# A change to a kernel

A Trainium2 kernel in Tile for eight cores. Each change is traced through the code before it is run; then its result is given, and at the end why.

## The inputs

From the reference program:

~~~python
kernel_name = 'mk_seq_preln_d1_jaxref_r8_404764'
~~~

The reference program's inputs, by name, type and shape, before any split over the cores:

~~~text
L0_attn_hidden_states: bfloat16 [2, 2048, 128]
L0_attn_rel_pos: bfloat16 [1]
L0_attn_Wq: bfloat16 [128, 128]
L0_attn_Wk: bfloat16 [128, 128]
L0_attn_Wv: bfloat16 [128, 128]
L0_attn_Wo: bfloat16 [128, 128]
L0_ffn_Wg: bfloat16 [128, 8]
L0_ffn_W1: bfloat16 [8, 128, 256]
L0_ffn_W2: bfloat16 [8, 256, 128]
~~~

## The kernel

This version passes the check below.

~~~python
import numpy as np
import ml_dtypes
import concourse.bass as bass
from concourse import mybir
from concourse.masks import make_identity
N_HEADS = 8
SEG = 512
NT = 4
EPS = 1e-5
A = mybir.AluOpType
F = mybir.ActivationFunctionType
AX = mybir.AxisListType
BF = mybir.dt.bfloat16
FP = mybir.dt.float32
def input_shard_spec():
    return {"L0_attn_hidden_states": ("core_a", ("core_b", "hbm"), None)}
def _tables():
    gamma = 1.0 - np.exp2(-5.0 - np.arange(N_HEADS, dtype=np.float64))
    i = np.arange(64)
    diff = i[None, :] - i[:, None]
    amask = np.zeros((2, 64, 4, 64))
    for g in range(4):
        for par in range(2):
            amask[par, :, g, :] = np.where(diff >= 0, 0.25 * gamma[2 * g + par] ** np.maximum(diff, 0), 0.0)
    gh = np.repeat(gamma, 16)
    t = np.arange(SEG)
    kdec = gh[None, None, :] ** (-(128 * np.arange(NT)[None, :, None] + np.arange(128)[:, None, None] + 1.0))
    qdec = 0.25 * gh[:, None] ** (t[None, :] + 1.0)
    par_row = (np.arange(128) // 16) % 2
    smask = (par_row[:, None] == (np.arange(32) // 16)[None, :]).astype(np.float64)
    kt_ = np.concatenate([kdec.reshape(128, -1), smask], axis=1)
    qt_ = np.concatenate([qdec, amask.reshape(128, -1)], axis=1)
    coef = np.zeros((8, 128, 8, 128))
    for p in range(8):
        for r in range(8):
            if r // 4 == p // 4 and r < p:
                coef[p, np.arange(128), r, np.arange(128)] = gh ** (SEG * (p - r))
    return [a.astype(ml_dtypes.bfloat16) for a in (kt_, qt_, coef.reshape(8, 128, 1024))]
def kernel(tc, ins, outs):
    nc = tc.nc
    E = mybir.EngineType
    with tc.sbuf_pool(name="sb", bufs=1) as sb, tc.psum_pool(name="ps", bufs=2) as ps, tc.manual_schedule(
            engines={E.PE, E.DVE, E.Activation, E.Pool, E.SP}):
        allst = sb.tile([128, 8, 32], BF, name="allst")
        ev = [sb.tile([128, 8, 256], BF, name=f"ev{h}") for h in range(2)]
        with tc.collective(replica_groups=[list(range(8))], shared_outs=[allst[:], ev[0][:], ev[1][:]], sems=3) as cc:
            _body(tc, nc, ins, outs[0], sb, ps, cc, allst, ev)
def _body(tc, nc, ins, out, sb, ps, cc, allst, ev):
    x = ins["L0_attn_hidden_states"]
    kt_np, qt_np, ct_np = _tables()
    ktab = nc.inline_tensor(kt_np)
    qtab = nc.inline_tensor(qt_np)
    ctab = nc.inline_tensor(ct_np)
    V, S, G, T = nc.vector, nc.scalar, nc.gpsimd, nc.tensor
    if True:
        def bank(tag, dt=FP):
            return ps.tile([128, 512], dt, name="bank" + tag, tag=tag, bufs=4 if tag == "A" else 2)
        xb = sb.tile([128, NT, 128], BF, name="xb")
        nc.sync.dma_start(out=xb[:], in_=x[0].rearrange("(n p) d -> p n d", p=128))
        wr = sb.tile([128, 3, 128], BF, name="wr")
        nc.sync.dma_start(out=wr[:, 0, :], in_=ins["L0_attn_Wk"][:, :])
        nc.sync.dma_start(out=wr[:, 1, :], in_=ins["L0_attn_Wv"][:, :])
        kta = sb.tile([128, 544], BF, name="kta")
        nc.sync.dma_start(out=kta[:], in_=ktab[:, :])
        kdec = kta[:, 0:512]
        smask = kta[:, 512:544]
        nc.sync.dma_start(out=wr[:, 2, :], in_=ins["L0_attn_Wq"][:, :])
        wo = sb.tile([128, 128], BF, name="wo")
        nc.sync.dma_start(out=wo[:], in_=ins["L0_attn_Wo"][:, :])
        wg = sb.tile([128, 8], BF, name="wg")
        nc.sync.dma_start(out=wg[:], in_=ins["L0_ffn_Wg"][:, :])
        qta = sb.tile([128, 768], BF, name="qta")
        nc.sync.dma_start(out=qta[:], in_=qtab[:, :])
        qdec = qta[:, 0:512]
        amask = qta[:, 512:768].rearrange("p (g c) -> p g c", g=4)
        w1 = sb.tile([128, 8, 128, 2], BF, name="w1")
        w2 = sb.tile([128, 8, 2, 128], BF, name="w2")
        nc.sync.dma_start(out=w1[:].rearrange("p e q k -> p e (q k)"), in_=ins["L0_ffn_W1"].rearrange("e d h -> d e h"))
        w2f = w2[:].rearrange("p e k d -> p e (k d)")
        w2d = ins["L0_ffn_W2"].rearrange("e (p k) d -> p e (k d)", k=2)
        for z in range(2):
            nc.sync.dma_start(out=w2f[:, 4 * z:4 * z + 4, :], in_=w2d[:, 4 * z:4 * z + 4, :])
        pid = nc.sync.partition_id()
        diag = sb.tile([128, 8, 128], BF, name="diag")
        nc.sync.dma_start(out=diag[:].rearrange("p r m -> p (r m)"),
                          in_=ctab[bass.ds(pid, 1), :, :].rearrange("o p r -> p (o r)"))
        xp = sb.tile([128, 2, 256], BF, name="xp")
        nc.sync.dma_start(out=xp[:], in_=x[0].rearrange("(h p k) d -> p h (k d)", h=2, k=2))
        S.preload_act_table_set("natural_log_exp_and_others")
        idb = sb.tile([128, 128], BF, name="idb")
        make_identity(nc, idb[:])
        ones = sb.tile([128, 1], BF, name="ones")
        G.memset(ones[:], 1.0 / 128)
        epsc = sb.tile([128, 1], FP, name="epsc")
        G.memset(epsc[:], EPS)
        vd = sb.tile([128, 8, 128], BF, name="vd")
        zt = sb.tile([128, 512], BF, name="zt")
        V.memset(zt[:], 0.0)
        V.memset(vd[:], 0.0)
        cmat = sb.tile([128, 128], BF, name="cmat")
        V.tensor_scalar(cmat[:], idb[:], -1.0 / 128, None, op0=A.add)
        wke = sb.tile([128, 2, 128], BF, name="wke")
        G.memset(wke[:], 0.0)
        def warm(n, cols=512):
            wbk = bank("B")
            for _ in range(n):
                T.matmul(wbk[:, 0:cols], zt[:, 0:128], zt[:, 0:cols], start=True, stop=True)
        warm(6)
        st = sb.tile([128, NT, 6], FP, name="st")
        mv = sb.tile([128, NT, 2], FP, name="mv")
        lnv = sb.tile([128, NT], FP, name="lnv")
        rs1 = sb.tile([128, NT], FP, name="rs1")
        xn = sb.tile([128, NT, 128], BF, name="xn")
        xt = sb.tile([128, 512], BF, name="xt")
        xr = sb.tile([128, 512], BF, name="xr")
        for par in range(2):
            G.tensor_copy(wke[:, par, :].rearrange("p (g r e) -> p g r e", g=4, r=2)[:, :, par, :],
                          wr[:, 0, :].rearrange("p (g r e) -> p g r e", g=4, r=2)[:, :, par, :])
        xrp = bank("B", BF)
        for n in range(NT):
            T.transpose(xrp[:, n * 128:(n + 1) * 128], xb[:, n, :], idb[:])
        warm(1)
        for h in range(2):
            hs = slice(2 * h, 2 * h + 2)
            for n in (2 * h, 2 * h + 1):
                V.bn_stats(st[:, n, :], xb[:, n, :])
            for n in (2 * h, 2 * h + 1):
                V.bn_aggr(mv[:, n, :], st[:, n, :])
            S.activation(lnv[:, hs], mv[:, hs, 1], F.Ln, bias=epsc[:])
            S.activation(rs1[:, hs], lnv[:, hs], F.Exp, scale=-0.5)
        S.copy(xr[:], xrp[:, 0:512])
        kd = sb.tile([128, NT, 128], BF, name="kd")
        vn = sb.tile([128, NT, 128], BF, name="vn")
        gw = bank("A")
        gwt = bank("A", BF)
        xtp = [bank("A", BF), bank("A", BF)]
        for h in range(2):
            for k in range(2):
                n = 2 * h + k
                V.tensor_scalar(xn[:, n, :], xb[:, n, :], mv[:, n, 0:1], rs1[:, n:n + 1], op0=A.subtract, op1=A.mult)
        kb = [bank("C"), bank("B")]
        vb = [bank("C"), bank("B")]
        def xnt(h):
            for k in range(2):
                T.transpose(xtp[h][:, k * 128:(k + 1) * 128], xn[:, 2 * h + k, :], idb[:])
            S.copy(xt[:, 256 * h:256 * h + 256], xtp[h][:, 0:256])
        def kv(h):
            for k in range(2):
                ns = slice(h * 256 + k * 128, h * 256 + k * 128 + 128)
                T.matmul(kb[h][:, k * 128:k * 128 + 128], xt[:, ns], wr[:, 0, :], start=True, stop=True)
            for k in range(2):
                ns = slice(h * 256 + k * 128, h * 256 + k * 128 + 128)
                T.matmul(vb[h][:, k * 128:k * 128 + 128], xt[:, ns], wr[:, 1, :], start=True, stop=True)
            hs = slice(2 * h, 2 * h + 2)
            V.tensor_tensor(kd[:, hs, :].rearrange("p n d -> p (n d)"), kb[h][:, 0:256], kdec[:, 256 * h:256 * h + 256], op=A.mult)
            S.copy(vn[:, hs, :].rearrange("p n d -> p (n d)"), vb[h][:, 0:256])
        wgx = sb.tile([128, 16], BF, name="wgx")
        wgo = sb.tile([128, 16], BF, name="wgo")
        wot = sb.tile([128, 128], BF, name="wot")
        wsum = sb.tile([128, 1], FP, name="wsum")
        wob = sb.tile([128, 1], BF, name="wob")
        T.matmul(gw[:, 0:8], cmat[:], wg[:], start=True, stop=True)
        T.transpose(gwt[:, 0:128], wo[:], idb[:])
        V.tensor_reduce(wsum[:], wo[:], axis=AX.X, op=A.add)
        V.tensor_scalar(wob[:], wsum[:], -1.0 / 128, None, op0=A.mult)
        xnt(0)
        xnt(1)
        kv(0)
        kv(1)
        S.copy(wgx[:, 0:8], gw[:, 0:8])
        kt2 = sb.tile([128, 8, 2, 64], BF, name="kt2")
        ktb = []
        for par in range(2):
            ktb.append(bank("A"))
            T.matmul(ktb[par][:], wke[:, par, :], xt[:], start=True, stop=True)
        qtb = bank("A")
        T.matmul(qtb[:], wr[:, 2, :], xt[:], start=True, stop=True)
        q = sb.tile([128, 512], BF, name="q")
        S.copy(kt2[:, :, 0, :], ktb[0][:].rearrange("p (c j) -> p c j", c=8))
        V.tensor_copy(kt2[:, :, 1, :], ktb[1][:].rearrange("p (c j) -> p c j", c=8))
        S.copy(q[:], qtb[:])
        S.copy(wot[:], gwt[:, 0:128])
        V.tensor_tensor(wgx[:, 8:16], gw[:, 0:8], wgx[:, 0:8], op=A.subtract)
        for cp in range(2):
            rows = slice(64, 128)
            src = slice(64 * cp, 64 * cp + 64)
            G.tensor_copy(vd[rows].rearrange("p (n c) (g r e) -> p n c g r e", c=2, g=4, r=2)[:, :, cp, :, 1, :],
                          vn[src].rearrange("p n (g r e) -> p n g r e", g=4, r=2)[:, :, :, 1, :])
        qd = sb.tile([128, 512], BF, name="qd")
        G.tensor_tensor(qd[:], q[:], qdec, op=A.mult)
        cgs = [slice(32 * g, 32 * g + 32) for g in range(4)]
        s4 = bank("C")
        for n in range(NT):
            for g in range(4):
                T.matmul(s4[cgs[g], 0:32], kd[:, n, cgs[g]], vn[:, n, cgs[g]], start=(n == 0), stop=(n == NT - 1),
                         tile_position=(0, 32 * g))
        lst = sb.tile([128, 32], BF, name="lst")
        V.tensor_tensor(lst[:], s4[:, 0:32], smask, op=A.mult)
        inc0 = cc.remote_dma_broadcast_einops(allst[:], lst[:], remote_sem=cc.sems[0], repeat="R p f -> S p R f")
        cc.wait_inc(cc.sems[0], inc0, acquire=[allst[:]])
        tb = bank("C")
        for n in range(3):
            for g in range(4):
                T.matmul(tb[cgs[g], n * 32:n * 32 + 32], kd[:, n, cgs[g]], vn[:, n, cgs[g]], start=True, stop=True,
                         tile_position=(0, 32 * g))
        for n in range(NT):
            for g in range(4):
                T.matmul(tb[cgs[g], 96 + n * 32:128 + n * 32], kd[0:64, n, cgs[g]], vn[0:64, n, cgs[g]], start=True,
                         stop=True, tile_position=(0, 32 * g))
        ssb = sb.tile([128, 7, 32], BF, name="ssb")
        V.tensor_tensor(ssb[:], tb[:, 0:224].rearrange("p (m c) -> p m c", m=7),
                        smask.unsqueeze(1).to_broadcast([128, 7, 32]), op=A.mult)
        gw2 = bank("A")
        ab = [bank("A") for _ in range(4)]
        att = sb.tile([128, 4, 8, 64], BF, name="att")
        raw = sb.tile([128, 2, 8, 64], BF, name="raw")
        am = [amask[:, g, :].unsqueeze(1).to_broadcast([128, 8, 64]) for g in range(4)]
        for g in range(4):
            for c in range(8):
                T.matmul(ab[g][:, c * 64:c * 64 + 64], kt2[cgs[g], c, :, :].rearrange("p a j -> p (a j)"),
                         q[cgs[g], c * 64:c * 64 + 64], start=True, stop=True, tile_position=(32 * g, 0))
            if g == 1:
                T.matmul(gw2[:, 0:8], wot[:], wgx[:, 0:8], start=True, stop=False)
                T.matmul(gw2[:, 0:8], wot[:], wgx[:, 8:16], start=False, stop=True)
        for g in range(2):
            V.tensor_tensor(att[:, g], ab[g][:].rearrange("p (c i) -> p c i", c=8), am[g], op=A.mult)
        for cp in range(2):
            rows = slice(0, 64)
            src = slice(64 * cp, 64 * cp + 64)
            S.copy(vd[rows].rearrange("p (n c) (g r e) -> p n c g r e", c=2, g=4, r=2)[:, :, cp, :, 0, :],
                   vn[src].rearrange("p n (g r e) -> p n g r e", g=4, r=2)[:, :, :, 0, :])
        for g in range(2):
            S.copy(raw[:, g].rearrange("p c i -> p (c i)"), ab[2 + g][:])
        S.copy(wgo[:, 0:8], gw2[:, 0:8])
        for g in range(2, 4):
            V.tensor_tensor(att[:, g], raw[:, g - 2], am[g], op=A.mult)
        V.tensor_tensor(wgo[:, 8:16], gw2[:, 0:8], wgo[:, 0:8], op=A.subtract)
        gb = bank("C")
        x2p = [bank("A"), bank("A")]
        for n in range(NT):
            h, k = n // 2, n % 2
            T.matmul(gb[:, n * 16:n * 16 + 16], xr[:, h * 256 + k:h * 256 + 256:2], wgx[:], start=(n == 0), stop=False)
        for h in range(2):
            T.matmul(x2p[h][:, 0:256], cmat[:], xr[:, 256 * h:256 * h + 256], start=True, stop=False)
        warm(2)
        ob = [bank("B"), bank("B")]
        def av(g):
            for c in range(8):
                T.matmul(ob[c // 4][cgs[g], (c % 4) * 64:(c % 4) * 64 + 64], vd[:, c, cgs[g]], att[:, g, c, :],
                         start=(c % 4 == 0), stop=False, tile_position=(0, 32 * g))
        def inter(gs, w, lo, hi, last=False):
            h = lo // 256
            for g in gs:
                T.matmul(ob[h][cgs[g], lo - 256 * h:hi - 256 * h], w[cgs[g], :], qd[cgs[g], lo:hi], start=False, stop=last,
                         tile_position=(32 * g, 32 * g))
        def inter_states(gs):
            inter(gs, ssb[:, 0, :], 128, 256)
            for n in range(2):
                inter(gs, ssb[:, n, :], 256, 512)
            inter(gs, ssb[:, 2, :], 384, 512)
            for n in range(NT):
                inter(gs, ssb[:, 3 + n, :], n * 128 + 64, n * 128 + 128)
        av(0)
        av(1)
        inter_states((0, 1))
        av(2)
        sip = bank("A")
        for r in range(8):
            T.matmul(sip[:, 0:32], diag[:, r, :], allst[:, r, :], start=(r == 0), stop=(r == 7))
        sin = sb.tile([128, 32], BF, name="sin")
        V.tensor_copy(sin[:], sip[:, 0:32])
        av(3)
        inter_states((2, 3))
        for h in range(2):
            inter(range(4), sin[:], 256 * h, 256 * h + 256, last=True)
        o = sb.tile([128, 512], BF, name="o")
        S.copy(o[:, 0:256], ob[0][:, 0:256])
        V.tensor_copy(o[:, 256:512], ob[1][:, 0:256])
        x2b = sb.tile([128, 2, 256], BF, name="x2b")
        x2q = sb.tile([128, 2, 256], BF, name="x2q")
        for h in range(2):
            hs = slice(256 * h, 256 * h + 256)
            T.matmul(x2p[h][:, 0:256], wo[:], o[:, hs], start=False, stop=False)
            T.matmul(x2p[h][:, 0:256], wob[:, 0:1].to_broadcast([128, 128]), o[:, hs], start=False, stop=True)
            S.copy(x2b[:, h, :], x2p[h][:, 0:256])
        for n in range(NT):
            h, k = n // 2, n % 2
            T.matmul(gb[:, n * 16:n * 16 + 16], o[:, h * 256 + k:h * 256 + 256:2], wgo[:], start=False, stop=(n == NT - 1))
        ops = bank("C")
        yb3 = [bank("B"), bank("B"), bank("C")]
        cw = sb.tile([128, 2, 8, 2], FP, name="cw")
        t4 = [128, NT]
        t48 = [128, NT, 8]
        def tl(shape, name):
            return sb.tile(shape, FP, name=name)
        l2, g2, r22, den, rd = [tl(t4, "g" + str(i)) for i in range(5)]
        lg, zc, zs, mx, ex, sel, selw, selu, ew, exu = [tl(t48, "h" + str(i)) for i in range(10)]
        def bc(a):
            return a.unsqueeze(2).to_broadcast(t48)
        def gate():
            V.tensor_reduce(lg[:], gb[:, 0:64].rearrange("p (n l e) -> p n e l", n=NT, l=2), axis=AX.X, op=A.add)
            V.tensor_tensor(x2q[:, 0, :], x2b[:, 0, :], x2b[:, 0, :], op=A.mult)
            V.max(mx[:, 0, :], lg[:, 0, :])
            V.max(mx[:, 1, :], lg[:, 1, :])
            V.tensor_tensor(x2q[:, 1, :], x2b[:, 1, :], x2b[:, 1, :], op=A.mult)
            V.max(mx[:, 2, :], lg[:, 2, :])
            V.max(mx[:, 3, :], lg[:, 3, :])
            V.tensor_tensor(zc[:], lg[:], bc(mx[:, :, 0]), op=A.subtract)
            V.tensor_tensor(sel[:], lg[:], bc(mx[:, :, 1]), op=A.is_ge)
            V.tensor_scalar(selw[:], sel[:], 1e-8, None, op0=A.add)
            yield
            for n in range(NT):
                h, k = n // 2, n % 2
                T.matmul(gb[:, 64 + n:65 + n], x2q[:, h, k:256:2], ones[:], start=True, stop=True)
            S.activation(l2[:], gb[:, 64:68], F.Ln, bias=epsc[:])
            S.activation(g2[:], l2[:], F.Exp, scale=-0.5)
            S.activation(r22[:], l2[:], F.Exp, scale=-1.0)
            yield
            V.tensor_tensor(zs[:], zc[:], bc(g2[:]), op=A.mult)
            V.tensor_tensor(selu[:], sel[:], bc(r22[:]), op=A.mult)
            S.activation(ex[:], zs[:], F.Exp)
            yield
            V.tensor_tensor(ew[:], ex[:], selw[:], op=A.mult)
            V.tensor_tensor(exu[:], ex[:], selu[:], op=A.mult)
            V.tensor_reduce(den[:], ew[:], axis=AX.X, op=A.add)
            V.reciprocal(rd[:], den[:])
            V.tensor_tensor(cw[:].rearrange("p h e k -> p h k e"),
                            exu[:].rearrange("p (h k) e -> p h k e", h=2),
                            rd[:].rearrange("p (h k) -> p h k", h=2).unsqueeze(3).to_broadcast([128, 2, 2, 8]), op=A.mult)
            yield
        steps = [(h, e) for h in range(2) for e in range(8)]
        rsq = {}
        ybs = {}
        ycs = {}
        def s_w1(s):
            h, e = steps[s]
            hb = bank("A")
            for k in range(2):
                T.matmul(hb[:, k * 256:k * 256 + 256], w1[:, e, :, k], x2b[:, h, :], start=True, stop=True)
            r = sb.tile([128, 512], BF, name="r", tag="r", bufs=8)
            S.activation(r[:], hb[:], F.Relu)
            rsq[s] = r
        def s_sq(s):
            r2 = sb.tile([128, 512], BF, name="r2", tag="r2", bufs=8)
            eng = G if s in POOL_SQ else V
            eng.tensor_tensor(r2[:], rsq[s][:], rsq[s][:], op=A.mult)
            rsq[s] = r2
        def s_w2(s):
            h, e = steps[s]
            if e % 2 == 0:
                ybs[s // 2] = yb3[s // 2 % 3]
            yb = ybs[s // 2]
            for k in range(2):
                c0 = ((e % 2) * 2 + k) * 128
                for hh in range(2):
                    T.matmul(yb[:, c0:c0 + 128], rsq[s][:, hh * 256 + k:hh * 256 + 256:2], w2[:, e, hh, :],
                             start=(hh == 0), stop=(hh == 1))
        def s_yc(s):
            h, e = steps[s]
            yb = ybs[s // 2]
            if e % 2 == 1:
                yc = sb.tile([128, 4, 128], BF, name="yc", tag="yc", bufs=2)
                V.tensor_tensor(yc[:], yb[:].rearrange("p (a d) -> p a d", a=4),
                                cw[:, h, e - 1:e + 1, :].rearrange("p e k -> p (e k)").unsqueeze(2).to_broadcast([128, 4, 128]), op=A.mult)
                ycs[s // 2] = yc
        def s_sum(p):
            h, ep = p // 4, p % 4
            for de in range(2):
                T.matmul(ops[:, h * 256:h * 256 + 256], idb[:], ycs[p][:, 2 * de:2 * de + 2, :].rearrange("p a d -> p (a d)"),
                         start=False, stop=(ep == 3 and de == 1))
        def s_attn(h):
            for k in range(2):
                n = 2 * h + k
                T.matmul(ops[:, h * 256 + k * 128:h * 256 + k * 128 + 128], o[:, h * 256 + k:h * 256 + 256:2], wo[:], start=(k == 0), stop=False)
        def s_fin(h):
            fin = sb.tile([128, 256], BF, name=f"fin{h}")
            V.tensor_tensor(fin[:], ops[:, h * 256:h * 256 + 256], xp[:, h, :], op=A.add)
            inc = cc.remote_dma_broadcast_einops(ev[h][:], fin[:], remote_sem=cc.sems[1 + h],
                                                 repeat="R p f -> S p R f")
            cc.wait_inc(cc.sems[1 + h], inc, acquire=[ev[h][:]])
            od = out.rearrange("b (s h p k) d -> h p (b s) (k d)", s=4, h=2, k=2)
            for z in range(2):
                nc.sync.dma_start(out=od[h, :, 4 * z:4 * z + 4, :], in_=ev[h][:, 4 * z:4 * z + 4, :])
        POOL_SQ = (2, 4, 6, 8, 10, 12, 14)
        gt = gate()
        for t in range(22):
            if t < 16:
                s_w1(t)
            if t == 0:
                next(gt)
                s_attn(0)
            if t == 1:
                next(gt)
            if 4 <= t and t % 2 == 1 and t - 4 < 16:
                s_yc(t - 4)
            if 0 <= t - 1 < 16:
                s_sq(t - 1)
            if t in (1, 2, 3):
                next(gt, None)
            if 0 <= t - 3 < 16:
                s_w2(t - 3)
            if t >= 7 and t % 2 == 1:
                p = (t - 7) // 2
                if p == 4:
                    s_attn(1)
                s_sum(p)
                if p % 4 == 3:
                    s_fin(p // 4)
~~~

## The check

Each version is built for the chip and then run in the instruction-level simulator with its race detector on. The run must end, and the outputs must be finite and agree with the reference within bounds. A version can fail by a data race, a semaphore race, a deadlock, NaN or inf, wrong values, a read of memory that it has not written, or a refusal by the build. The simulator fills memory that was never written with NaN and refuses most reads of bytes that still belong to an earlier tile. Tile gives a tile its slot at its first write; tiles of one tag take their slots in the order in which the code first writes them, while other ready work may be reordered; a deadlock over slots is found when the kernel is built. The race detector takes semaphore waits and drains, with what follows from them, as order. Queue order serves between TensorE's matmuls and transposes, except in the row-tile case below; on another engine it does not order a compute instruction's write after an earlier compute instruction's read, whatever the distance. It also counts as data races, when nothing orders them, two engines on one PSUM bank and 32-partition quadrant, reads included; two matmuls from different row tiles of one tiling mode into one bank and quadrant; and two Pool instructions in which different Q7 cores both read or both write the same 16 partitions, the cores being counted from each operand's start partition. A wait on an engine's compute instruction covers its earlier compute instructions. Most reads of SBUF or PSUM bytes last written under another tensor's name are refused, padding included.

## Change 1, to the kernel above

~~~diff
--- before.py
+++ after.py
@@ -56,7 +56,9 @@
         def bank(tag, dt=FP):
             return ps.tile([128, 512], dt, name="bank" + tag, tag=tag, bufs=4 if tag == "A" else 2)
         xb = sb.tile([128, NT, 128], BF, name="xb")
-        nc.sync.dma_start(out=xb[:], in_=x[0].rearrange("(n p) d -> p n d", p=128))
+        xd = x[0].rearrange("(n p) d -> p n d", p=128)
+        nc.sync.dma_start(out=xb[:, 0:2, :], in_=xd[:, 0:2, :])
+        nc.scalar.dma_start(out=xb[:, 2:4, :], in_=xd[:, 2:4, :])
         wr = sb.tile([128, 3, 128], BF, name="wr")
         nc.sync.dma_start(out=wr[:, 0, :], in_=ins["L0_attn_Wk"][:, :])
         nc.sync.dma_start(out=wr[:, 1, :], in_=ins["L0_attn_Wv"][:, :])
@@ -89,6 +91,9 @@
         S.preload_act_table_set("natural_log_exp_and_others")
         idb = sb.tile([128, 128], BF, name="idb")
         make_identity(nc, idb[:])
+        idr = sb.tile([128, 2], BF, name="idr")
+        with nc.allow_low_precision(reason="sums of zeros and one 1"):
+            V.tensor_reduce(idr[:], idb[:].rearrange("p (g z) -> p z g", g=4)[:, 0:2, :], axis=AX.X, op=A.add)
         ones = sb.tile([128, 1], BF, name="ones")
         G.memset(ones[:], 1.0 / 128)
         epsc = sb.tile([128, 1], FP, name="epsc")
@@ -163,11 +168,13 @@
         T.transpose(gwt[:, 0:128], wo[:], idb[:])
         V.tensor_reduce(wsum[:], wo[:], axis=AX.X, op=A.add)
         V.tensor_scalar(wob[:], wsum[:], -1.0 / 128, None, op0=A.mult)
+        S.copy(wgx[:, 0:8], gw[:, 0:8])
+        V.tensor_tensor(wgx[:, 8:16], gw[:, 0:8], wgx[:, 0:8], op=A.subtract)
+        S.copy(wot[:], gwt[:, 0:128])
         xnt(0)
         xnt(1)
         kv(0)
         kv(1)
-        S.copy(wgx[:, 0:8], gw[:, 0:8])
         kt2 = sb.tile([128, 8, 2, 64], BF, name="kt2")
         ktb = []
         for par in range(2):
@@ -179,8 +186,6 @@
         S.copy(kt2[:, :, 0, :], ktb[0][:].rearrange("p (c j) -> p c j", c=8))
         V.tensor_copy(kt2[:, :, 1, :], ktb[1][:].rearrange("p (c j) -> p c j", c=8))
         S.copy(q[:], qtb[:])
-        S.copy(wot[:], gwt[:, 0:128])
-        V.tensor_tensor(wgx[:, 8:16], gw[:, 0:8], wgx[:, 0:8], op=A.subtract)
         for cp in range(2):
             rows = slice(64, 128)
             src = slice(64 * cp, 64 * cp + 64)
@@ -211,6 +216,8 @@
         V.tensor_tensor(ssb[:], tb[:, 0:224].rearrange("p (m c) -> p m c", m=7),
                         smask.unsqueeze(1).to_broadcast([128, 7, 32]), op=A.mult)
         gw2 = bank("A")
+        T.matmul(gw2[:, 0:8], wot[:], wgx[:, 0:8], start=True, stop=False)
+        T.matmul(gw2[:, 0:8], wot[:], wgx[:, 8:16], start=False, stop=True)
         ab = [bank("A") for _ in range(4)]
         att = sb.tile([128, 4, 8, 64], BF, name="att")
         raw = sb.tile([128, 2, 8, 64], BF, name="raw")
@@ -219,11 +226,10 @@
             for c in range(8):
                 T.matmul(ab[g][:, c * 64:c * 64 + 64], kt2[cgs[g], c, :, :].rearrange("p a j -> p (a j)"),
                          q[cgs[g], c * 64:c * 64 + 64], start=True, stop=True, tile_position=(32 * g, 0))
-            if g == 1:
-                T.matmul(gw2[:, 0:8], wot[:], wgx[:, 0:8], start=True, stop=False)
-                T.matmul(gw2[:, 0:8], wot[:], wgx[:, 8:16], start=False, stop=True)
+        V.tensor_tensor(wgo[:, 8:16], gw2[:, 0:8], wgo[:, 0:8], op=A.subtract)
         for g in range(2):
             V.tensor_tensor(att[:, g], ab[g][:].rearrange("p (c i) -> p c i", c=8), am[g], op=A.mult)
+        S.copy(wgo[:, 0:8], gw2[:, 0:8])
         for cp in range(2):
             rows = slice(0, 64)
             src = slice(64 * cp, 64 * cp + 64)
@@ -231,18 +237,8 @@
                    vn[src].rearrange("p n (g r e) -> p n g r e", g=4, r=2)[:, :, :, 0, :])
         for g in range(2):
             S.copy(raw[:, g].rearrange("p c i -> p (c i)"), ab[2 + g][:])
-        S.copy(wgo[:, 0:8], gw2[:, 0:8])
         for g in range(2, 4):
             V.tensor_tensor(att[:, g], raw[:, g - 2], am[g], op=A.mult)
-        V.tensor_tensor(wgo[:, 8:16], gw2[:, 0:8], wgo[:, 0:8], op=A.subtract)
-        gb = bank("C")
-        x2p = [bank("A"), bank("A")]
-        for n in range(NT):
-            h, k = n // 2, n % 2
-            T.matmul(gb[:, n * 16:n * 16 + 16], xr[:, h * 256 + k:h * 256 + 256:2], wgx[:], start=(n == 0), stop=False)
-        for h in range(2):
-            T.matmul(x2p[h][:, 0:256], cmat[:], xr[:, 256 * h:256 * h + 256], start=True, stop=False)
-        warm(2)
         ob = [bank("B"), bank("B")]
         def av(g):
             for c in range(8):
@@ -263,6 +259,13 @@
         av(0)
         av(1)
         inter_states((0, 1))
+        gb = bank("C")
+        x2p = [bank("A"), bank("A")]
+        for n in range(NT):
+            h, k = n // 2, n % 2
+            T.matmul(gb[:, n * 16:n * 16 + 16], xr[:, h * 256 + k:h * 256 + 256:2], wgx[:], start=(n == 0), stop=False)
+        for h in range(2):
+            T.matmul(x2p[h][:, 0:256], cmat[:], xr[:, 256 * h:256 * h + 256], start=True, stop=False)
         av(2)
         sip = bank("A")
         for r in range(8):
@@ -297,6 +300,13 @@
         lg, zc, zs, mx, ex, sel, selw, selu, ew, exu = [tl(t48, "h" + str(i)) for i in range(10)]
         def bc(a):
             return a.unsqueeze(2).to_broadcast(t48)
+        scx = sb.tile([128, 2, 4, 32], BF, name="scx")
+        G.memset(scx[:], 0.0)
+        one2 = sb.tile([128, 2, 128], BF, name="one2")
+        G.tensor_copy(one2[:].rearrange("p j m -> p (j m)"), idr[:, 0:2].unsqueeze(2).to_broadcast([128, 2, 128]))
+        hx, sh = [sb.tile([128, 2, 8], FP, name="hx" + str(i)) for i in range(2)]
+        lnd, rsd, srd = [sb.tile([128, 2], FP, name="rd" + str(i)) for i in range(3)]
+        sct = sb.tile([128, 256], BF, name="sct")
         def gate():
             V.tensor_reduce(lg[:], gb[:, 0:64].rearrange("p (n l e) -> p n e l", n=NT, l=2), axis=AX.X, op=A.add)
             V.tensor_tensor(x2q[:, 0, :], x2b[:, 0, :], x2b[:, 0, :], op=A.mult)
@@ -318,25 +328,47 @@
             yield
             V.tensor_tensor(zs[:], zc[:], bc(g2[:]), op=A.mult)
             V.tensor_tensor(selu[:], sel[:], bc(r22[:]), op=A.mult)
+            yield
             S.activation(ex[:], zs[:], F.Exp)
+            S.activation(hx[:], zs[:, 2:4, :], F.Exp, scale=0.5)
             yield
             V.tensor_tensor(ew[:], ex[:], selw[:], op=A.mult)
             V.tensor_tensor(exu[:], ex[:], selu[:], op=A.mult)
             V.tensor_reduce(den[:], ew[:], axis=AX.X, op=A.add)
+            V.tensor_tensor(sh[:], hx[:], sel[:, 2:4, :], op=A.mult)
             V.reciprocal(rd[:], den[:])
             V.tensor_tensor(cw[:].rearrange("p h e k -> p h k e"),
                             exu[:].rearrange("p (h k) e -> p h k e", h=2),
                             rd[:].rearrange("p (h k) -> p h k", h=2).unsqueeze(3).to_broadcast([128, 2, 2, 8]), op=A.mult)
             yield
-        steps = [(h, e) for h in range(2) for e in range(8)]
+            S.activation(lnd[:], den[:, 2:4], F.Ln)
+            S.activation(rsd[:], lnd[:], F.Exp, scale=-0.5)
+            yield
+            V.tensor_tensor(srd[:], rsd[:], g2[:, 2:4], op=A.mult)
+            V.tensor_tensor(scx[:, :, :, 0:2], sh[:].rearrange("p k (g j) -> p k g j", j=2),
+                            srd[:].unsqueeze(2).unsqueeze(3).to_broadcast([128, 2, 4, 2]), op=A.mult)
+            yield
+            b = bank("A")
+            for k in range(2):
+                T.matmul(b[:, k:256:2], scx[:, k].rearrange("p g z -> p (g z)"), idb[:], start=True, stop=True)
+            S.copy(sct[:], b[:, 0:256])
+            yield
         rsq = {}
         ybs = {}
         ycs = {}
+        x2c = sb.tile([128, 8, 256], BF, name="x2c")
+        def s_x2c(g):
+            b = bank("A")
+            for j in range(2):
+                T.matmul(b[:, j * 256:j * 256 + 256], one2[cgs[g], j, :], sct[cgs[g], :], start=True, stop=True,
+                         tile_position=(32 * g, 0))
+            V.tensor_tensor(x2c[:, 2 * g:2 * g + 2, :], b[:].rearrange("p (j t) -> p j t", j=2),
+                            x2b[:, 1, :].unsqueeze(1).to_broadcast([128, 2, 256]), op=A.mult)
         def s_w1(s):
-            h, e = steps[s]
+            h, e = s // 8, s % 8
             hb = bank("A")
             for k in range(2):
-                T.matmul(hb[:, k * 256:k * 256 + 256], w1[:, e, :, k], x2b[:, h, :], start=True, stop=True)
+                T.matmul(hb[:, k * 256:k * 256 + 256], w1[:, e, :, k], x2c[:, e, :] if h else x2b[:, 0, :], start=True, stop=True)
             r = sb.tile([128, 512], BF, name="r", tag="r", bufs=8)
             S.activation(r[:], hb[:], F.Relu)
             rsq[s] = r
@@ -346,32 +378,29 @@
             eng.tensor_tensor(r2[:], rsq[s][:], rsq[s][:], op=A.mult)
             rsq[s] = r2
         def s_w2(s):
-            h, e = steps[s]
-            if e % 2 == 0:
-                ybs[s // 2] = yb3[s // 2 % 3]
-            yb = ybs[s // 2]
-            for k in range(2):
-                c0 = ((e % 2) * 2 + k) * 128
+            h, e = s // 8, s % 8
+            for k in range(2):
+                if h == 0:
+                    c0 = ((e % 2) * 2 + k) * 128
+                    dst = yb3[s // 2 % 3][:, c0:c0 + 128]
+                else:
+                    dst = ops[:, 256 + k * 128:384 + k * 128]
                 for hh in range(2):
-                    T.matmul(yb[:, c0:c0 + 128], rsq[s][:, hh * 256 + k:hh * 256 + 256:2], w2[:, e, hh, :],
-                             start=(hh == 0), stop=(hh == 1))
-        def s_yc(s):
-            h, e = steps[s]
-            yb = ybs[s // 2]
-            if e % 2 == 1:
-                yc = sb.tile([128, 4, 128], BF, name="yc", tag="yc", bufs=2)
-                V.tensor_tensor(yc[:], yb[:].rearrange("p (a d) -> p a d", a=4),
-                                cw[:, h, e - 1:e + 1, :].rearrange("p e k -> p (e k)").unsqueeze(2).to_broadcast([128, 4, 128]), op=A.mult)
-                ycs[s // 2] = yc
+                    T.matmul(dst, rsq[s][:, hh * 256 + k:hh * 256 + 256:2], w2[:, e, hh, :],
+                             start=(h == 0 and hh == 0), stop=(hh == 1 and (h == 0 or (e == 7 and k == 1))))
+        def s_yc(p):
+            yc = sb.tile([128, 4, 128], BF, name="yc", tag="yc", bufs=2)
+            V.tensor_tensor(yc[:], yb3[p % 3][:].rearrange("p (a d) -> p a d", a=4),
+                            cw[:, 0, 2 * p:2 * p + 2, :].rearrange("p e k -> p (e k)").unsqueeze(2).to_broadcast([128, 4, 128]), op=A.mult)
+            ycs[p] = yc
         def s_sum(p):
-            h, ep = p // 4, p % 4
             for de in range(2):
-                T.matmul(ops[:, h * 256:h * 256 + 256], idb[:], ycs[p][:, 2 * de:2 * de + 2, :].rearrange("p a d -> p (a d)"),
-                         start=False, stop=(ep == 3 and de == 1))
+                T.matmul(ops[:, 0:256], idb[:], ycs[p][:, 2 * de:2 * de + 2, :].rearrange("p a d -> p (a d)"),
+                         start=False, stop=(p == 3 and de == 1))
         def s_attn(h):
             for k in range(2):
-                n = 2 * h + k
-                T.matmul(ops[:, h * 256 + k * 128:h * 256 + k * 128 + 128], o[:, h * 256 + k:h * 256 + 256:2], wo[:], start=(k == 0), stop=False)
+                T.matmul(ops[:, h * 256 + k * 128:h * 256 + k * 128 + 128], o[:, h * 256 + k:h * 256 + 256:2], wo[:],
+                         start=(k == 0), stop=False)
         def s_fin(h):
             fin = sb.tile([128, 256], BF, name=f"fin{h}")
             V.tensor_tensor(fin[:], ops[:, h * 256:h * 256 + 256], xp[:, h, :], op=A.add)
@@ -381,9 +410,11 @@
             od = out.rearrange("b (s h p k) d -> h p (b s) (k d)", s=4, h=2, k=2)
             for z in range(2):
                 nc.sync.dma_start(out=od[h, :, 4 * z:4 * z + 4, :], in_=ev[h][:, 4 * z:4 * z + 4, :])
-        POOL_SQ = (2, 4, 6, 8, 10, 12, 14)
+        POOL_SQ = (3, 5, 7, 9, 11, 13)
         gt = gate()
-        for t in range(22):
+        for t in range(20):
+            if 8 <= t < 16 and t % 2 == 0:
+                s_x2c((t - 8) // 2)
             if t < 16:
                 s_w1(t)
             if t == 0:
@@ -391,18 +422,26 @@
                 s_attn(0)
             if t == 1:
                 next(gt)
-            if 4 <= t and t % 2 == 1 and t - 4 < 16:
-                s_yc(t - 4)
+            if t in (5, 7, 9, 11):
+                s_yc((t - 5) // 2)
             if 0 <= t - 1 < 16:
                 s_sq(t - 1)
-            if t in (1, 2, 3):
-                next(gt, None)
+            if t == 1:
+                next(gt)
+            if t in (2, 3, 4, 5, 6):
+                next(gt)
             if 0 <= t - 3 < 16:
-                s_w2(t - 3)
-            if t >= 7 and t % 2 == 1:
-                p = (t - 7) // 2
-                if p == 4:
+                if t - 3 == 8:
+                    pass
+                if t == 12:
                     s_attn(1)
-                s_sum(p)
-                if p % 4 == 3:
-                    s_fin(p // 4)
+                    for u in (8, 9):
+                        s_w2(u)
+                elif t != 11:
+                    s_w2(t - 3)
+            if t in (7, 9, 11):
+                s_sum((t - 7) // 2)
+            if t == 11:
+                s_sum(3)
+                s_fin(0)
+        s_fin(1)
~~~

### Trace

1. The hunks, in the diff's order.
 - `xb` loads as two DMAs, tiles 0:2 from SP and 2:4 from Activation.
 - New `idr` [128,2] comes from a VectorE reduce of `idb`.
 - The `wgx` copy, the `wgx` subtract and the `wot` copy move ahead of `xnt(0)`.
 - The `gw2` matmuls (tag A) move ahead of the `ab` matmuls.
 - The two `wgo` lines move. The subtract now stands after the `ab` loop and the copy after the first two `att` products.
 - `gb` (tag C), `x2p` (tag A) and their matmuls move after `inter_states((0, 1))`; `warm(2)` goes.
 - New `scx`, `one2`, `hx`, `sh`, `lnd`, `rsd`, `srd`, `sct`; the gate gains stages.
 - New `x2c` and `s_x2c`; `s_w1`, `s_w2`, `s_yc` and `s_sum` change for half 1, which accumulates in `ops[:, 256:512]`.
 - `POOL_SQ` and the step loop change, to 20 trips.

2. Split load. `xd[:, 0:2, :]` and `xd[:, 2:4, :]` cover disjoint bytes of `xb`. Readers are `T.transpose(..., xb[:, n, :], ...)`, `bn_stats` and the `V.tensor_scalar` that writes `xn`, tracked through the tile. Both halves are written before any read, and a DMA from Activation is HWDGE by the Trainium skill's DMA page. Closed.

3. `idr`. The view `p (g z) -> p z g` with g=4 gives [128,32,4], sliced to [128,2,4]; the X reduce gives [128,2]. Row p, column z holds 1 where p % 32 == z. The bf16 output stands inside `allow_low_precision`. Both operands are SBUF, and `make_identity` precedes it. Closed.

4. `wgx` and `wot`. Order is now `T.matmul(gw...)`, `T.transpose(gwt...)`, `S.copy(wgx[:, 0:8], gw[:, 0:8])`, then the subtract reading `wgx[:, 0:8]`. Here the copy writes the low columns before the subtract reads them, so high part and residual are right. `wot` is written before the `gw2` matmuls. Closed.

5. Does `gw2` ahead of `ab` deadlock tag A? Four slots, in first-write order: gw 0, gwt 1, xtp0 2, xtp1 3, ktb0 0, ktb1 1, qtb 2, gw2 3, ab0 0, ab1 1, ab2 2, ab3 3. `ab[3]` needs the readers of `gw2` done: the `wgo` subtract on VectorE and the `wgo` copy on ScalarE. Neither has a printed dependence on `ab`. On VectorE the subtract stands ahead of the `att` products; on ScalarE the copy stands ahead of the `raw` copies. TensorE waits for both and neither waits for `ab[3]`. No cycle follows from these lines.

6. The `wgo` pair itself. After the change the code reads:
 `V.tensor_tensor(wgo[:, 8:16], gw2[:, 0:8], wgo[:, 0:8], op=A.subtract)`
 then two `att` products, then `S.copy(wgo[:, 0:8], gw2[:, 0:8])`.
 Who writes `wgo[:, 0:8]` before the subtract reads it? `wgo = sb.tile([128, 16], BF, name="wgo")` only makes the tile. No memset, DMA or other copy names it; `make_identity` and the memsets name other tiles. The one writer of columns 0:8 is the copy, which now comes later. The removed lines had the copy first.

7. Could a schedule still put the copy first? Dependencies are taken in the order of the code, so the later copy is a write after the subtract's read and waits for it. The subtract is ready once `gw2` is written. Its third operand is therefore 8 columns, 16 bytes per partition, that nothing wrote on any schedule. `wgo[:, 8:16]` would then feed `gb` through `T.matmul(gb..., wgo[:], ...)`, so the gate logits `lg` would carry the fill. The read itself is the first event, and it is certain.

8. `gb` and `x2p` moved. `x2p` takes tag A slots after `ab` 0 and 1, whose `att` readers precede; `sip` follows in slot 2. Slots 0 and 1 are held until the `x2b` copies, and slots 2 and 3 serve `sip` and later. `gb` is in C after `tb`, whose reader `ssb` precedes. First `gb` matmul has `start=(n == 0)`, and later ones find cleared bits and overwrite. Closed.

9. Gate count. Yields: after `selw`, `r22`, `selu`, `hx`, `cw`, `rsd`, `scx`, `sct`, eight in all. Calls: t=0 one, t=1 two, t=2 to 6 five, also eight. `cw` is done at t=3 and first read by `s_yc(0)` at t=5; `sct` is done at t=6 and read by `s_x2c(0)` at t=8. Closed.

10. `s_x2c`. `one2[cgs[g], j, :]` has 1 on row 32g+j and `scx` columns 2 to 31 of each group are zero from the memset, so row 32g+j of `sct` is broadcast for expert 2g+j. Each g has its own bank, with one row tile (32g, 0) in it. `scx[:, k]` against `idb` writes columns k:256:2, matching the token order of `x2b`. The scale is exp(zs/2)·sel·g2/sqrt(den), whose square is the old weight but for the 1e-8 kept only in `den`. Closed.

11. `ops`. At t=11 `s_sum(3)` and `s_fin(0)` finish half 0 and `w2` of step 8 is held back. At t=12 `s_attn(1)` starts with k=0, clearing the bank's bits, not its data, as the Trainium skill's PSUM page states; k=1 overwrites columns 384:512. Then steps 8 and 9 accumulate, t=13 gives 10, and t=18 gives 15 with the last stop. Step 8's `r2` lives within eight buffers. Closed.

12. Weighing. The new expert path, the slots and the gate stages hold on the printed lines. Step 6 leaves a read of `wgo[:, 0:8]` ahead of its only writer, on every schedule. The NaN fill would spread to the logits afterwards, but the unwritten read comes first. The forecast is a failure by a read of memory that was never written, with NaN as the nearest alternative form of the report.

Verdict before the run: it reads memory that it has not written, or goes out of bounds (chance of passing: 3 in 100).

### Result

The version read memory that it had not written, or went out of bounds.

~~~text
concourse.bass_interp.WorkerFailure: Worker process crashed during simulation: 1 (exit code 1), 2 (exit code 1), 3 (exit code 1), 4 (exit code 1), 5 (exit code 1), 6 (exit code 1), 7 (exit code 1), 8 (exit code 1)
Worker 1 raised RuntimeError: Attempt to read data for sbuf tensor wgo_208 (id: 37) accessed memory that's uninitialized
(The other workers' errors are in this exception's `raised`, and on stderr.)
~~~

## Trying a fix

Steps 6 and 7 found this fault. The message's `wgo_208` is `wgo`, read by the moved subtract in columns 0:8; worker 1 reports it and all 8 workers crash. The repair must put the `wgo[:, 0:8]` copy before that subtract, keeping the early `gw2`.

~~~diff
--- before.py
+++ after.py
@@ -227,8 +227,8 @@
                 T.matmul(ab[g][:, c * 64:c * 64 + 64], kt2[cgs[g], c, :, :].rearrange("p a j -> p (a j)"),
                          q[cgs[g], c * 64:c * 64 + 64], start=True, stop=True, tile_position=(32 * g, 0))
+        S.copy(wgo[:, 0:8], gw2[:, 0:8])
         V.tensor_tensor(wgo[:, 8:16], gw2[:, 0:8], wgo[:, 0:8], op=A.subtract)
         for g in range(2):
             V.tensor_tensor(att[:, g], ab[g][:].rearrange("p (c i) -> p c i", c=8), am[g], op=A.mult)
-        S.copy(wgo[:, 0:8], gw2[:, 0:8])
         for cp in range(2):
             rows = slice(0, 64)
~~~

The copy writes columns 0:8 before the subtract reads them, and both finish without any `ab` bank, so `ab[3]` can take the slot of `gw2` without a cycle. No tile or slot is added. The remaining risk is a second fault hidden behind this early crash, in the new `scx`, `sct`, `x2c` path or the shared `ops` bank; recounting their writers and slots found none. Chance of passing: 88 in 100.

The patched version passed the check.

The pass confirms that the swapped pair was the only fault the check could see here. The patch, which was not run on a chip, cures it and keeps the early `gw2`. On VectorE the first two `att` products now stand behind a subtract that waits for the ScalarE copy. By the code, moving the subtract below the copy's old place would also remove the unwritten read.

## Why change 1 failed

The deciding rule is the check's stated refusal of a read of memory that the version has not written; the order comes from the code. Before the change the copy stood first, and that alone protected the subtract's third operand.

A chip would be harmed (not run): the subtract would take whatever those SBUF bytes held, and `wgo[:, 8:16]` feeds the gate logits through the `gb` matmuls.

The trace in hindsight. The forecast was right, and by the real cause. Step 6 decided it by asking who writes the columns before the subtract; step 7 closed the chance of a rescue by reordering. Recounted: 8 bf16 columns are 16 bytes; the gate has eight yields and eight calls; the tag A slots in step 5 and their wrap for `ab` are as given.

One remark in step 10 is false, without bearing on the result: the old weight also had the 1e-8 only in `den`, since `exu` is built from `selu`, which is `sel` times `r22`. The squared scale is the old weight up to rounding, with no exception.

The failing version itself reached the simulation, and a deadlock over slots is found when the kernel is built, which bears out step 5. The patched version's pass settles steps 8 to 11 for the simulator: the moved `gb` and `x2p`, the gate stages, and accumulation in `ops` are the same lines there.

To carry over. When a change moves a pair of lines that write one half of a tile and then read it to form the other half, check that some line ahead of the reader in the code still writes those bytes: the moved writer, or another one.
